# A change to a kernel

A Trainium2 kernel in raw Bass. Each change is traced through the code before it is run; then its result is given, and at the end why.

## The inputs

From the reference program:

~~~python
kernel_name = 'mk_flamingo_gated_d4_seqx_r4_61c94e'
~~~

The reference program's inputs, by name, type and shape:

~~~text
x: float32 [2, 1024, 256]
ctx_1024: float32 [2, 154, 256]
mask_BxS2_bk0: bool [2, 154]
g_xattn: float32 [4]
g_ffn: float32 [4]
L0_xattn_w_q: float32 [256, 256]
L0_xattn_w_k: float32 [256, 256]
L0_xattn_w_v: float32 [256, 256]
L0_ffn_Wr: float32 [256, 8]
L0_ffn_W1: float32 [8, 256, 1024]
L0_ffn_b1: float32 [8, 1024]
L0_ffn_W2: float32 [8, 1024, 256]
L0_ffn_b2: float32 [8, 256]
L1_xattn_ln_x_g: float32 [256]
L1_xattn_ln_x_b: float32 [256]
L1_xattn_ln_l_g: float32 [256]
L1_xattn_ln_l_b: float32 [256]
L1_xattn_q_gamma: float32 [64]
L1_xattn_k_gamma: float32 [64]
L1_xattn_W_q: float32 [256, 256]
L1_xattn_W_kv: float32 [256, 512]
L1_xattn_W_out: float32 [256, 256]
L1_xattn_b_out: float32 [256]
L1_ffn_W1: float32 [8, 256, 512]
L1_ffn_b1: float32 [8, 512]
L1_ffn_W3: float32 [8, 256, 512]
L1_ffn_b3: float32 [8, 512]
L1_ffn_W2: float32 [8, 512, 256]
L1_ffn_b2: float32 [8, 256]
L1_ffn_Wg: float32 [256, 8]
L1_ffn_bg: float32 [8]
L1_ffn_Wf: float32 [256, 256]
L1_ffn_bf: float32 [256]
L2_xattn_w_sim: float32 [768]
L2_xattn_b_sim: float32 [1]
L2_xattn_W_qv: float32 [1024, 256]
L2_xattn_b_qv: float32 [256]
L2_ffn_gate_w: float32 [8, 256]
L2_ffn_gate_b: float32 [8]
L2_ffn_rms_w: float32 [8]
L2_ffn_w1: float32 [8, 256, 512]
L2_ffn_b1: float32 [8, 512]
L2_ffn_w2: float32 [8, 512, 256]
L2_ffn_b2: float32 [8, 256]
L3_xattn_ln_g: float32 [256]
L3_xattn_ln_b: float32 [256]
L3_xattn_Wq: float32 [256, 1024]
L3_xattn_Wkv: float32 [256, 2048]
L3_xattn_Wm: float32 [256, 1024]
L3_xattn_Wo: float32 [1024, 256]
L3_xattn_bo: float32 [256]
L3_ffn_wg: float32 [32, 256]
L3_ffn_w1: float32 [32, 256, 256]
L3_ffn_w2: float32 [32, 256, 256]
L3_ffn_w3: float32 [32, 256, 256]
L3_ffn_sw1: float32 [256, 256]
L3_ffn_sw2: float32 [256, 256]
L3_ffn_sw3: float32 [256, 256]
~~~

## The kernel

This version passes the check below. Parts that the changes do not touch are left out, as marked.

~~~python
from contextlib import ExitStack, contextmanager
import concourse.bass as bass
from concourse import mybir
F32 = mybir.dt.float32
F32R = mybir.dt.float32r
I32 = mybir.dt.int32
U32 = mybir.dt.uint32
ALU = mybir.AluOpType
ACT = mybir.ActivationFunctionType
AX = mybir.AxisListType
P = 128
BATCH, SEQ, D = 2, 1024, 256
# ... lines 13 to 22 left out
    def __init__(self, engine, sem, first=0):
        self.engine, self.sem, self.first, self.n = engine, sem, first, 0
# ... lines 25 to 47 left out
def row_statistics(dve, chip, sem, first, source, twice=False):
# ... lines 49 to 55 left out
def aggregate(dve, sem, first, stats, mean, inv_std, small, twice=False):
# ... lines 57 to 96 left out
    def sb(name, shape, dtype=F32):
        return stack.enter_context(nc.sbuf_tensor(f"{stage}_{name}", shape, dtype))
# ... lines 99 to 101 left out
    def sem(name):
        semaphores.append(nc.alloc_semaphore(name=f"{stage}_{name}"))
        return semaphores[-1]
# ... lines 105 to 113 left out
        sb, _, _ = scope(nc, stack, "chip", clear=False)
# ... lines 115 to 125 left out
        self.before = sb("before", [P, P])
# ... lines 127 to 131 left out
def setup(nc, chip, I):
    with ExitStack() as stack:
        sb, psum, sem = scope(nc, stack, "setup")
# ... lines 135 to 139 left out
        def _(sp):
# ... lines 141 to 144 left out
            sp.dma_start(chip.gates[:, 0:4], I["g_xattn"].partition_broadcast(P)).then_inc(loaded, 16)
            sp.dma_start(chip.gates[:, 4:8], I["g_ffn"].partition_broadcast(P)).then_inc(loaded, 16)
# ... lines 147 to 177 left out
def l0_attention(nc, chip, I):
    with ExitStack() as stack:
        sb, psum, sem = scope(nc, stack, "l0a")
# ... lines 181 to 282 left out
        def _(dve):
# ... lines 284 to 295 left out
            def run(i, more):
# ... lines 297 to 305 left out
                for u in range(BATCH):
                    t = i + u * BATCH_TILES
                    step = Steps(dve, dve_steps, i * 6 + 3 * u)
                    step(dve.reciprocal(factor[:, u:u + 1], total[:, u:u + 1]))
# ... lines 310 to 315 left out
def spread(ap, n):
    return ap.unsqueeze(2).to_broadcast([ap.shape[0], ap.shape[1], n])
# ... lines 318 to 374 left out
def show_slots(dve, step, sem, place, slot, lane, column, lanes, columns, ids, at_column, of_token, at_lane):
# ... lines 376 to 379 left out
    step(dve.tensor_tensor(at_column, spread(column, width), columns.unsqueeze(1).to_broadcast([P, entries, width]), ALU.is_equal))
    step(dve.tensor_tensor(of_token, at_column, spread(ids, width), ALU.mult))
    for n in range(0, entries, TABLE_CHUNK):
        dve.tensor_tensor(at_lane[:, n:n + TABLE_CHUNK, :], spread(lane[:, n:n + TABLE_CHUNK], P),
                          lanes.unsqueeze(1).to_broadcast([P, TABLE_CHUNK, P]), ALU.is_equal).then_inc(sem, 1)
# ... lines 385 to 391 left out
def token_table(dve, step, sums, own, spare, table):
    step(dve.scalar_tensor_tensor(spare, sums, 0.0, own.to_broadcast([P, sums.shape[1]]), ALU.is_equal, ALU.mult))
# ... lines 394 to 419 left out
def mean_offsets(dve, step, chip, offset, p_sums):
    experts = offset.shape[2]
    step(dve.tensor_tensor(offset, spread(chip.mean[:], experts), p_sums.unsqueeze(1).to_broadcast([P, TILES, experts]), ALU.mult))
def l0_ffn(nc, chip, I):
# ... lines 424 to 431 left out
    with ExitStack() as stack:
        sb, psum, sem = scope(nc, stack, "l0f")
# ... lines 434 to 458 left out
        (loaded, b_loaded, b2_loaded, zeroed, rows_kept, constants, norm_steps, b1_turned, b1_kept, routed, exped, chose, ranked, route_steps,
         lanes_shown, inverted, tabled, placed, x_loaded, x_turned, x_kept, h_done, h_kept, y_done, y_kept, y_stored, added, y_free, passed) = (sem(n) for n in (
            "loaded", "b_loaded", "b2_loaded", "zeroed", "rows_kept", "constants", "norm_steps", "b1_turned", "b1_kept", "routed", "exped", "chose", "ranked",
            "route_steps", "lanes_shown", "inverted", "tabled", "placed", "x_loaded", "x_turned", "x_kept", "h_done", "h_kept", "y_done", "y_kept",
            "y_stored", "added", "y_free", "passed"))
# ... lines 464 to 471 left out
        def _(sp):
# ... lines 473 to 482 left out
            sp.dma_start(b2[:], I["L0_ffn_b2"].partition_broadcast(P)).then_inc(b2_loaded, 16)
# ... lines 484 to 530 left out
        def _(pe):
# ... lines 532 to 538 left out
            invert_slots(pe, p_route[:, 384:384 + SLOT_TILES], at_lane[:], of_token[:], lanes_shown).then_inc(inverted, 1)
# ... lines 540 to 549 left out
            with pe.Fori(0, E // 2) as i:
                for u in range(2):
                    pe.wait_ge(w_loaded[u], i * 32 + 32)
                    pe.sem_inc(passed, 1)
# ... lines 554 to 592 left out
        def _(dve):
# ... lines 594 to 608 left out
            step(dve.reciprocal(weight[:], weight[:]))
# ... lines 610 to 621 left out
            dve.wait_ge(inverted, 1)
# ... lines 623 to 643 left out
def l1_ffn(nc, chip, I):
# ... lines 645 to 651 left out
    with ExitStack() as stack:
        sb, psum, sem = scope(nc, stack, "l1f")
# ... lines 654 to 684 left out
        (loaded, b_loaded, b2_loaded, zeroed, rows_kept, constants, norm_steps, b_turned, b_kept, routed, exped, chose,
         ranked, route_steps, lanes_shown, inverted, placed, x_loaded, x_turned, x_kept, h_done, h3_kept, h13_kept,
         h_kept, y_done, y_kept, y_stored, all_stored, y_free, passed, mix_steps, mixed_turned, mixed_kept, out_done,
         added, biased) = (sem(n) for n in (
            "loaded", "b_loaded", "b2_loaded", "zeroed", "rows_kept", "constants", "norm_steps", "b_turned", "b_kept",
            "routed", "exped", "chose", "ranked", "route_steps", "lanes_shown", "inverted", "placed", "x_loaded",
            "x_turned", "x_kept", "h_done", "h3_kept", "h13_kept", "h_kept", "y_done", "y_kept", "y_stored",
            "all_stored", "y_free", "passed", "mix_steps", "mixed_turned", "mixed_kept", "out_done", "added", "biased"))
# ... lines 693 to 705 left out
        def _(sp):
            sp.dma_start(wg[:], I["L1_ffn_Wg"].rearrange("(c p) e -> p c e", p=P)).then_inc(loaded, 16)
            sp.dma_start(bg[:], I["L1_ffn_bg"].partition_broadcast(P)).then_inc(loaded, 16)
            for n, b in enumerate(("L1_ffn_b1", "L1_ffn_b3")):
                sp.dma_start(b13_rows[n * E * FC:(n + 1) * E * FC, :], I[b].rearrange("e (c p) -> (e c) p", p=P)).then_inc(b_loaded, 16)
            sp.dma_start(gbf[:], I["L1_ffn_bf"].partition_broadcast(P)).then_inc(b2_loaded, 16)
            sp.dma_start(b2[:], I["L1_ffn_b2"].partition_broadcast(P)).then_inc(b2_loaded, 16)
# ... lines 713 to 770 left out
        def _(pe):
# ... lines 772 to 778 left out
            invert_slots(pe, p_route[:, 384:384 + SLOT_TILES], at_lane[:], of_token[:], lanes_shown).then_inc(inverted, 1)
# ... lines 780 to 789 left out
            with pe.Fori(0, E // 2) as i:
                for u in range(2):
                    pe.wait_ge(w_loaded[u], i * 48 + 48)
                    pe.sem_inc(passed, 1)
# ... lines 794 to 861 left out
        def _(dve):
# ... lines 863 to 870 left out
            step(dve.tensor_tensor(logits[:], logits[:], bg[:].unsqueeze(1).to_broadcast([P, TILES, E]), ALU.add))
# ... lines 872 to 881 left out
            step(dve.reciprocal(total[:], total[:]))
            step(dve.tensor_tensor(weight[:], weight[:], total[:].unsqueeze(1).to_broadcast([P, K, TILES]), ALU.mult))
# ... lines 884 to 894 left out
            dve.wait_ge(inverted, 1)
            step(dve.tensor_copy(signed[:], p_route[:, 384:384 + SLOT_TILES]))
            step(dve.scalar_tensor_tensor(padding[:], signed[:], 0.0, own[:].to_broadcast([P, SLOT_TILES]), ALU.is_equal, ALU.mult))
# ... lines 898 to 913 left out
            for t in range(0, TILES, 4):
                dve.tensor_tensor(chip.x[:, t:t + 4, :], chip.x[:, t:t + 4, :], gbf[:].unsqueeze(1).to_broadcast([P, 4, D]), ALU.add
# ... lines 916 to 952 left out
def l2_attention(nc, chip, I):
    with ExitStack() as stack:
        sb, psum, sem = scope(nc, stack, "l2a")
# ... lines 956 to 983 left out
        def _(sp):
            sp.dma_start(wsim_rows[:], I["L2_xattn_w_sim"].rearrange("(c p) -> c p", p=P)).then_inc(loaded, 16)
            sp.dma_start(b_sim[:], I["L2_xattn_b_sim"].rearrange("(a d) -> a d", a=1)).then_inc(loaded, 16)
            sp.dma_start(b_qv[:], I["L2_xattn_b_qv"].partition_broadcast(P)).then_inc(loaded, 16)
# ... lines 988 to 1121 left out
        def _(pool):
            pool.wait_ge(gb_made, 1)
            for i in range(STEPS):
                pool.wait_ge(staged, 2 * i + 2)
                pool.tensor_tensor(pair(chip.x, i), pair(chip.x, i), b_qv[:].unsqueeze(1).to_broadcast([P, BATCH, D]), ALU.add
# ... lines 1127 to 1134 left out
        def _(dve):
# ... lines 1136 to 1146 left out
            def scale(i):
                dve.wait_ge(exped, 2 * i + 2)
                step = Steps(dve, scaled, 2 * i)
                step(dve.reciprocal(factor[:, i % 2, :], total[:, i % 2, :]))
# ... lines 1151 to 1200 left out
            step(dve.reciprocal(inv_sums[:], pa[:, 1, 0:BATCH]))
# ... lines 1202 to 1209 left out
def l2_ffn(nc, chip, I):
    E, F = 8, 512
    FC = F // P
    BLOCK = 512
    BLOCKS = TOKENS // BLOCK
    with ExitStack() as stack:
        sb, psum, sem = scope(nc, stack, "l2f")
# ... lines 1217 to 1224 left out
        hidden = sb("hidden", [P, FC, BLOCK])
        hidden_hi, hidden_lo = sb("hidden_hi", [P, 2, FC, BLOCK], F32R), sb("hidden_lo", [P, 2, FC, BLOCK], F32R)
# ... lines 1227 to 1232 left out
        w_hi_made, w_lo_made, x_hi_made, x_lo_made, lo_made, passed = (sem(n) for n in ("w_hi_made", "w_lo_made", "x_hi_made", "x_lo_made", "lo_made", "passed"))
# ... lines 1234 to 1245 left out
        def _(sp):
# ... lines 1247 to 1249 left out
            sp.dma_start(gate_b[:], I["L2_ffn_gate_b"].partition_broadcast(P)).then_inc(loaded, 16)
            sp.dma_start(rms_w[:], I["L2_ffn_rms_w"].partition_broadcast(P)).then_inc(loaded, 16)
# ... lines 1252 to 1258 left out
        def _(pool):
            with pool.Fori(0, E // 2) as i:
                for u in range(2):
                    pool.wait_ge(w_loaded[u], i * 32 + 32)
                    pool.wait_ge(y_done, i * (4 * BLOCKS) + (2 * (u + 1) * BLOCKS + 1))
                    pool.sem_inc(passed, 1)
                    pool.tensor_copy(w_hi[:, u, :, :], w[:, u, :, :]).then_inc(w_hi_made, 1)
        @block.tensor
        def _(pe):
# ... lines 1268 to 1281 left out
            def run(i, more):
                first = more
                def make_hidden(n):
# ... lines 1285 to 1290 left out
                    tokens = slice(b * BLOCK, (b + 1) * BLOCK)
# ... lines 1292 to 1320 left out
        def _(act):
            turn_act(act, chip, turn, p_h)
            act.wait_ge(gate_kept, 3)
            for b in range(BLOCKS):
                tokens = slice(b * BLOCK, (b + 1) * BLOCK)
# ... lines 1326 to 1344 left out
        def _(dve):
# ... lines 1346 to 1355 left out
            for b in range(BLOCKS):
                tokens = slice(b * BLOCK, (b + 1) * BLOCK)
# ... lines 1358 to 1362 left out
            step(dve.tensor_tensor(logits[:], p_s[:, 1, 0:TILES * E].rearrange("p (t e) -> p t e", e=E),
                                   gate_b[:].unsqueeze(1).to_broadcast([P, TILES, E]), ALU.add))
# ... lines 1365 to 1368 left out
            step(dve.tensor_tensor(logits[:], logits[:], rms_w[:].unsqueeze(1).to_broadcast([P, TILES, E]), ALU.mult))
# ... lines 1370 to 1373 left out
            step(dve.tensor_copy(y[:], b2_sum[:].unsqueeze(1).to_broadcast([P, TILES, D])))
# ... lines 1375 to 1400 left out
            step(dve.reciprocal(weight[:], weight[:]))
            step(dve.tensor_scalar(other[:], weight[:], 1e-6, None, ALU.add))
            step(dve.reciprocal(other[:], other[:]))
# ... lines 1404 to 1410 left out
HEAD = 64
KEYS = SEQ + CTX
KEY_CHUNKS = 10
BLOCK = 512
BLOCKS_PER_BATCH = SEQ // BLOCK
# ... lines 1416 to 1419 left out
FIRST_OUT, LAST_OUT = ("o0", "o1", "o2", "o3"), ("o4", "o5", "o6", "o7")
OWN_FIRST, OWN_LAST = ("e0", "e1", "e2", "e3"), ("e4", "e5", "e6", "e7")
def key_chunk(c):
    if c < BATCH_TILES:
        return c * P, P
    row, rows = CHUNKS[c - BATCH_TILES]
    return SEQ + row, rows
def part_columns(part):
    if part == "kc":
        return slice(SEQ, KEYS)
    return slice(int(part[1]) * BLOCK, (int(part[1]) + 1) * BLOCK)
def head_rows(h):
    return (slice(0, HEAD), slice(HEAD, P)) if h == 0 else (slice(HEAD, P), slice(0, HEAD))
def extra_rows(h):
    return slice(HEAD, HEAD + 8) if h == 0 else slice(0, 8)
def second_rows(h):
    return slice(0, HEAD + 8) if h == 0 else slice(0, P)
class Uses:
    def __init__(self, names, done, read, maxima):
        self.names, self.done, self.read, self.maxima = names, done, read, maxima
    def bank(self, name):
        return self.names.index(name) % 2
    def done_with(self, name):
        return self.done + (self.names.index(name) + 1)
    def read_before(self, name):
        return self.read + self.names.index(name) // 2
    def read_with(self, name):
        return self.read + (self.names.index(name) // 2 + 1)
class Attention:
    def __init__(self, sb, psum, sem, projected, gate, split=False, out_t=None):
        self.gate, self.split = gate, split
        self.lag = 4 if split else 2
        self.slots_together = 1 if split else 2
        self.pt_slots = 5 if split else 4
        self.exp_slots = 4
        self.prepares = 8 if split else 7
        self.q1 = sb("q1", [P, 2, 2, SEQ], F32R)
        self.q2 = sb("q2", [P, 2, 2, SEQ], F32R)
        self.k1 = sb("k1", [P, 2, 2, KEYS], F32R)
        self.k2 = sb("k2", [P, 2, 2, KEYS], F32R)
        self.v = sb("v", [P, 2, KEY_CHUNKS, 2, HEAD + 1], F32R if split else F32)
        self.pt = sb("pt", [P, 4, BLOCK])
        if split:
            self.v_lo = sb("v_lo", [P, 2, KEY_CHUNKS, 2, HEAD + 1], F32R)
            self.pt_hi, self.pt_lo = sb("pt_hi", [P, self.pt_slots, BLOCK], F32R), sb("pt_lo", [P, self.pt_slots, BLOCK], F32R)
            self.v_kept, self.lo_made = sem("v_kept"), sem("lo_made")
# ... lines 1466 to 1474 stand in the diff
        self.first_banks = (banks[:, 0:3, :], banks[:, 3:6, :])
        self.side = psum("side", [P, 2, 512])
        self.side_read = [sem("side_read0"), sem("side_read1")]
# ... lines 1478 to 1486 stand in the diff
            self.order = list(Q_PARTS + V_PARTS + FIRST_OUT + ("nA",) + LAST_OUT + ("nB",))
        else:
            self.order = list(FIRST_OUT + ("nA",) + LAST_OUT + ("nB",))
        self.prologue = Uses(self.first_order, 0, 0, 0)
    def uses_before(self, unit):
        first, each = len(self.first_order), len(self.order)
        return unit * each + first, unit * (each // 2) + first // 2
    def cycle(self, unit):
        done, read = self.uses_before(unit)
        return Uses(self.order, done, read, unit * 16 + 16)
    def last(self, unit):
        done, read = self.uses_before(unit)
        return Uses(list(FIRST_OUT + LAST_OUT + OWN_FIRST), done, read, 0)
    def epilogue(self, unit):
        done, read = self.uses_before(unit)
        return Uses(list(OWN_LAST), done + 12, read + 6, 0)
class Projection:
    def __init__(self, pe, act, dve, kept, keys_ready, w_out_ready, w_out):
        self.pe, self.act, self.dve, self.kept, self.keys_ready = pe, act, dve, kept, keys_ready
        self.w_out_ready, self.w_out = w_out_ready, w_out
class Mask:
    def __init__(self, row, ones, columns):
        self.row, self.ones, self.columns = row, ones, columns
def attention_prepare(pool, chip, a):
    ones = lambda ap: pool.memset(ap.bitcast(F32), 1.0).then_inc(a.prepared, 1)
    zeros = lambda ap: pool.memset(ap.bitcast(F32), 0.0).then_inc(a.prepared, 1)
    ones(a.k2[HEAD:HEAD + 8, :, 0, :])
    zeros(a.k2[0:HEAD, :, 1, :])
    zeros(a.q2[0:HEAD, :, 1, :])
    pool.wait_ge(a.prepared, 2)
    ones(a.k2[0:8, :, 1, :])
    ones(a.v[:, :, :, :, HEAD:HEAD + 1])
    if a.split:
        zeros(a.v_lo[:, :, :, :, HEAD:HEAD + 1])
    zeros(a.out_t[:, 1, :])
    pool.tensor_scalar(a.minus[:], chip.ident[0:8, 0:8], -1.0, None, ALU.mult).then_inc(a.prepared, 1)
def is_first(unit):
    return isinstance(unit, int) and unit == 0
def number(unit, g):
    return unit * GROUPS + (g + 1)
def side_pe(pe, chip, a, uses, name, unit, u, project):
    bank = a.side[:, uses.bank(name), :]
    if not (isinstance(unit, int) and uses is a.prologue and uses.read_before(name) == 0):
        pe.wait_ge(a.side_read[uses.bank(name)], uses.read_before(name))
    if name[0] == "n":
        h = "AB".index(name[1])
        pe.wait_ge(a.maxed, uses.maxima + 8 * (h + 1))
        ins = pe.transpose(bank[0:8, 0:P], a.maxima[:, h * 8:h * 8 + 8], chip.ident[:])
    elif name[0] == "o":
        t = int(name[1])
        if t == 0:
            pe.wait_ge(a.ot_done, number(unit, -3) + 3)
            project.w_out_ready(pe, unit, u)
        if t == 4:
            pe.wait_ge(a.ot_done, number(unit, -1) + 3)
        ins = pe.matmul(bank[:, 0:D], a.out_t[:, 1 - u, t * P:(t + 1) * P], project.w_out(unit), start=True, stop=True)
    elif name[0] == "e":
        t = int(name[1])
        if t % 4 == 0:
            pe.wait_ge(a.ot_done, number(unit, 1 if t == 0 else 3) + 3)
            project.w_out_ready(pe, unit + 1, 1 - u)
        ins = pe.matmul(bank[:, 0:D], a.out_t[:, u, t * P:(t + 1) * P], project.w_out(unit + 1), start=True, stop=True)
# ... lines 1549 to 1551 left out
def scores_pe(pe, a, unit, u, n, mask, uses, project):
# ... lines 1553 to 1562 left out
    for c in range(3):
        at, end = c * BLOCK, min((c + 1) * BLOCK, KEYS)
# ... lines 1565 to 1584 left out
def attention_pe(pe, chip, a, unit, u, uses, project, mask=None, following=True):
    slots = side_slots(bool(a.parts))
    pe.wait_ge(a.k_doubled, unit * 96 + 96)
    before = uses.read
# ... lines 1589 to 1592 left out
    def multiply_values(unit, u, n):
        b, h, c = n // 20, (n // 10) % 2, n % 10
        row, rows = key_chunk(c)
        if a.split:
# ... lines 1597 to 1599 left out
        if c == 0:
            pe.wait_ge(a.o_kept, number(unit, n // 10))
        slot = n % a.pt_slots
        parts = ((a.v, a.pt_hi), (a.v_lo, a.pt_hi), (a.v, a.pt_lo)) if a.split else ((a.v, a.pt),)
        for k, (v, pt) in enumerate(parts):
            ins = pe.matmul(a.o_bank[0:HEAD + 1, :], v[0:rows, u, c, h, :], pt[0:rows, slot, :],
                            start=c == 0 and k == 0, stop=c == KEY_CHUNKS - 1 and k == len(parts) - 1)
        ins.then_inc(a.pv_done, 1)
    def multiply_keys(n):
# ... lines 1609 to 1611 left out
        queries = slice(b * BLOCK, (b + 1) * BLOCK)
# ... lines 1613 to 1624 left out
    for at in range(0, SLOTS_OF_UNIT, a.slots_together):
# ... lines 1626 to 1630 left out
        for n in together:
            if n >= a.lag:
                multiply_values(unit, u, n - a.lag)
            elif not is_first(unit):
                multiply_values(unit - 1, 1 - u, SLOTS_OF_UNIT + n - a.lag)
    if not following:
        for n in range(SLOTS_OF_UNIT - a.lag, SLOTS_OF_UNIT):
            multiply_values(unit, u, n)
def attention_act(act, a, unit, u, uses, scale, project, mask=None, following=True):
    slots = side_slots(bool(a.parts))
    for n in range(SLOTS_OF_UNIT):
        b, h, c = n // 20, (n // 10) % 2, n % 10
        row, rows = key_chunk(c)
        act.wait_ge(a.pv_done, unit * SLOTS_OF_UNIT + (n + 1))
        act.wait_ge(a.st_done, unit * SLOTS_OF_UNIT + (n + 1))
        if n % 10 == a.lag and n > 10:
            keep_group(act, a, unit, n // 10 - 1)
        if n == a.lag and not is_first(unit):
            keep_group(act, a, unit - 1, GROUPS - 1)
        bias = mask.columns[0:rows, u * 2 + c - 8:u * 2 + c - 7] if mask is not None and c >= 8 else 0.0
        if a.split:
# ... lines 1652 to 1662 left out
def keep_group(act, a, unit, g):
    act.wait_ge(a.pv_done, unit * SLOTS_OF_UNIT + (10 * (g + 1) + a.pt_slots))
    act.wait_ge(a.ot_done, number(unit, g) + 1)
    act.copy(a.out[0:HEAD + 1, g % 2, :], a.o_bank[0:HEAD + 1, :]).then_inc(a.o_kept, 1)
def keep_part_act(act, a, uses, name, unit, u):
# ... lines 1668 to 1671 left out
    if name[0] == "v":
        j = int(name[1])
        for c in (2 * j, 2 * j + 1):
            _, rows = key_chunk(c)
            ins = act.copy(a.v[0:rows, u, c, :, 0:HEAD],
                           bank[0:rows, (c % 2) * P:(c % 2 + 1) * P].rearrange("p (h d) -> p h d", h=2))
        ins.then_inc(a.v_kept if a.split else a.side_read[uses.bank(name)], 1)
        return
    to, columns = (a.q1 if name[0] == "q" else a.k1), part_columns(name)
    for h in range(2):
        hi, _ = head_rows(h)
        act.copy(to[hi, u, h, columns], bank[hi, 0:columns.stop - columns.start]).then_inc(a.hi_kept, 1)
def keep_part_dve(dve, a, uses, name, unit, u):
    bank = a.side[:, uses.bank(name), :]
    if name[0] == "n":
        h = "AB".index(name[1])
        dve.wait_ge(a.side_done, uses.done_with(name))
        dve.tensor_tensor(a.q2[extra_rows(h), u, h, :].rearrange("p (t q) -> p t q", q=P),
                          bank[0:8, 0:P].unsqueeze(1).to_broadcast([8, 8, P]), spread(a.minus[:], P), ALU.mult
                          ).then_inc(a.side_read[uses.bank(name)], 1)
        return
    if name[0] == "v" and a.split:
        j = int(name[1])
        dve.wait_ge(a.v_kept, unit * 5 + (j + 1))
        for c in (2 * j, 2 * j + 1):
            _, rows = key_chunk(c)
            ins = dve.tensor_tensor(a.v_lo[0:rows, u, c, :, 0:HEAD],
                                    bank[0:rows, (c % 2) * P:(c % 2 + 1) * P].rearrange("p (h d) -> p h d", h=2),
                                    a.v[0:rows, u, c, :, 0:HEAD].bitcast(F32), ALU.subtract)
        ins.then_inc(a.side_read[uses.bank(name)], 1)
    if name not in Q_PARTS:
        return
    columns = part_columns(name)
    dve.wait_ge(a.hi_kept, unit * 10 + 2 * (Q_PARTS.index(name) + 1))
    for h in range(2):
        hi, other = head_rows(h)
        source = a.q1 if name[0] == "q" else a.k1
        out = a.q2[hi, u, h, columns] if name[0] == "q" else a.k1[other, u, h, columns]
        ins = dve.tensor_tensor(out, bank[hi, 0:columns.stop - columns.start], source[hi, u, h, columns].bitcast(F32), ALU.subtract)
    ins.then_inc(a.side_read[uses.bank(name)], 1)
def add_output(dve, chip, a, uses, name, u):
    t = int(name[1]) + u * BATCH_TILES
    dve.wait_ge(a.side_done, uses.done_with(name))
    dve.scalar_tensor_tensor(chip.x[:, t, :], a.side[:, uses.bank(name), 0:D], a.gate, chip.x[:, t, :],
                             ALU.mult, ALU.add).then_inc(a.side_read[uses.bank(name)], 1)
def largest(dve, a, unit, n):
    banks = a.s_bank if unit is not None else a.first_banks[n % 2]
    dve.wait_ge(a.scored, (n + 1) if unit is None else unit * 16 + (n + 1))
    dve.tensor_reduce(a.maxima[:, n:n + 1], banks.rearrange("p a b -> p (a b)")[:, 0:KEYS], AX.X, ALU.max).then_inc(a.maxed, 1)
# ... lines 1721 to 1729 stand in the diff
                if name[0] in "oe":
                    add_output(dve, chip, a, uses, name, 1 - u if name[0] == "o" else u)
                else:
                    keep_part_dve(dve, a, uses, name, unit + 1, 1 - u)
        if following:
            if project.dve is not None:
                project.dve(dve, unit + 1, 1 - u, n)
            for m in range(16):
                if score_slot(m) == n:
                    largest(dve, a, unit + 1, m)
        if a.split:
            slot, rows = n % a.pt_slots, key_chunk(n % 10)[1]
# ... lines 1742 to 1767 stand in the diff
    for g in range(GROUPS - 1):
        scale_group(pool, a, number(unit, g), g, u)
# ... lines 1770 to 1783 stand in the diff
        act.mul(a.out[0:HEAD, 1, n * P:(n + 1) * P], chip.ones[0:HEAD, :], 0.0)
        ins = act.copy(a.out[HEAD:HEAD + 1, 1, n * P:(n + 1) * P], chip.ones[HEAD:HEAD + 1, :])
    ins.then_inc(a.o_kept, 1)
# ... lines 1787 to 1793 stand in the diff
        scale_group(pool, a, k, 3, 1)
def double_parts(sp, a, unit, u):
    for j, name in enumerate(Q_PARTS):
        sp.wait_ge(a.hi_kept, unit * 10 + 2 * (j + 1))
        columns = part_columns(name)
        for h in range(2):
            hi, other = head_rows(h)
            if name[0] == "q":
                sp.dma_start(a.q1[other, u, h, columns].bitcast(F32), a.q1[hi, u, h, columns].bitcast(F32)).then_inc(a.q_doubled, 16)
            else:
                sp.dma_start(a.k2[hi, u, h, columns].bitcast(F32), a.k1[hi, u, h, columns].bitcast(F32)).then_inc(a.k_doubled, 16)
def first_maxima_pe(pe, chip, a, project, mask=None):
    for name in a.parts:
        side_pe(pe, chip, a, a.prologue, name, 0, 0, project)
    for h in range(2):
        for m in range(8):
            scores_pe(pe, a, None, 0, 8 * h + m, mask, a.prologue, project)
        side_pe(pe, chip, a, a.prologue, "n" + "AB"[h], 0, 0, project)
    pe.wait_ge(a.prepared, a.prepares)
def first_maxima_dve(dve, a):
    for h in range(2):
        for m in range(8):
            largest(dve, a, None, 8 * h + m)
        dve.wait_ge(a.prepared, a.prepares)
        keep_part_dve(dve, a, a.prologue, "n" + "AB"[h], 0, 0)
def attention_units(engine, pairs, cycle):
    units = BATCH * pairs
    cycle(0, 0, True)
    if pairs > 2:
        with engine.Fori(0, pairs - 2) as i:
            cycle(i * BATCH + 1, 1, True)
            cycle(i * BATCH + 2, 0, True)
    cycle(units - 3, 1, True)
    cycle(units - 2, 0, True)
    cycle(units - 1, 1, False)
BIAS_STEPS = TILES // 2
def add_bias_pool(pool, chip, turn, gb_made, gb):
    pool.wait_ge(gb_made, 1)
    pool.wait_ge(turn.staged, TILES)
    for t in range(0, TILES, 2):
        pool.tensor_tensor(chip.x[:, t:t + 2, :], chip.x[:, t:t + 2, :], gb.unsqueeze(1).to_broadcast([P, 2, D]), ALU.add
                           ).then_inc(gb_made, 1)
def l1_attention(nc, chip, I):
    PAIRS = 2
    INNER = 2 * HEAD * PAIRS
    HEADS = 2 * PAIRS
    CT = 2 * BATCH
    SCALE = HEAD ** -0.5
    OFF = 1e30
    with ExitStack() as kept_stack:
        sb, _, sem = scope(nc, kept_stack, "l1a")
# ... lines 1845 to 1852 left out
        with ExitStack() as stack:
# ... lines 1854 to 1878 left out
            def _(sp):
                for k, name in enumerate(("ln_x_g", "ln_x_b", "ln_l_g", "ln_l_b")):
                    sp.dma_start(rows_in[2 * k:2 * k + 2, :], I["L1_xattn_" + name].rearrange("(c p) -> c p", p=P)).then_inc(loaded, 16)
                for k, name in enumerate(("q_gamma", "k_gamma")):
                    for h in range(2):
                        sp.dma_start(rows_in[8 + k:9 + k, h * HEAD:(h + 1) * HEAD],
                                     I["L1_xattn_" + name].rearrange("(a d) -> a d", a=1)).then_inc(loaded, 16)
                sp.dma_start(mask_bytes[:], I["mask_BxS2_bk0"].rearrange("b c -> (b c)").rearrange("(a d) -> a d", a=1)).then_inc(loaded, 16)
                sp.dma_start(gb[:], I["L1_xattn_b_out"].partition_broadcast(P)).then_inc(loaded, 16)
# ... lines 1888 to 2002 left out
            def _(dve):
# ... lines 2004 to 2021 left out
                def add_squares(n):
# ... lines 2023 to 2025 left out
                    dve.tensor_reduce(sums[0:rows, n, first // HEAD:2 * HEADS],
                                      squares[0:rows, n % 2, first:2 * INNER].rearrange("p (h d) -> p h d", d=HEAD), AX.X, ALU.add
                                      ).then_inc(reduced, 1)
                def find_roots(half_of):
# ... lines 2030 to 2032 left out
                    step(dve.tensor_scalar(part(sums), part(sums), HEAD * 1e-16, None, ALU.max))
                    inverse_root(dve, step, part(inv), part(sums), 1.0 / HEAD, 0.0, (part(value), part(half)))
                def scale_tile(n):
# ... lines 2036 to 2038 left out
                    part = qk[0:rows, t, first:2 * INNER].rearrange("p (h d) -> p h d", d=HEAD)
                    dve.tensor_tensor(part, part, spread(inv[0:rows, n, first // HEAD:2 * HEADS], HEAD), ALU.mult).then_inc(scaled, 1)
# ... lines 2041 to 2049 left out
        with ExitStack() as stack:
            sb, psum, sem = scope(nc, stack, "l1a2")
            a = Attention(sb, psum, sem, projected=False, gate=chip.gates[:, 1:2],
                                  out_t=chip.xn[:, 0:8, :].rearrange("p (u t) d -> p u (t d)", u=2))
# ... lines 2054 to 2061 left out
            def keep_hi_act(act, unit, u, n):
                if 2 <= n < 7:
                    name = Q_PARTS[n - 2]
                    to = a.q1 if name[0] == "q" else a.k1
                    for h in range(2):
                        hi, _ = head_rows(h)
                        act.copy(to[hi, u, h, part_columns(name)], source_of(name, unit // 2, u)[hi]).then_inc(a.hi_kept, 1)
                if n == 7:
                    for h in range(2):
                        at = unit // 2 * P + h * HEAD
                        act.copy(a.v[:, u, 0:8, h, 0:HEAD], v_all[:, u * 8:u * 8 + 8, at:at + HEAD])
                        for c in range(2):
                            rows = CHUNKS[c][1]
                            act.copy(a.v[0:rows, u, 8 + c, h, 0:HEAD], v_all[0:rows, TILES + 2 * u + c, at:at + HEAD])
            def keep_lo_dve(dve, unit, u, n):
                if not 2 <= n < 7:
                    return
                name = Q_PARTS[n - 2]
                dve.wait_ge(a.hi_kept, unit * 10 + 2 * (n - 1))
                for h in range(2):
                    hi, other = head_rows(h)
                    columns = part_columns(name)
                    hi_values = (a.q1 if name[0] == "q" else a.k1)[hi, u, h, columns].bitcast(F32)
                    out = a.q2[hi, u, h, columns] if name[0] == "q" else a.k1[other, u, h, columns]
                    ins = dve.tensor_tensor(out, source_of(name, unit // 2, u)[hi], hi_values, ALU.subtract)
                ins.then_inc(lo_kept, 1)
            project = Projection(
                pe=None, act=keep_hi_act, dve=keep_lo_dve, kept=None,
                keys_ready=lambda pe, unit, uses: pe.wait_ge(lo_kept, unit * 5 + 5),
                w_out_ready=lambda pe, unit, u: None,
                w_out=lambda unit: wo[:, max(unit - 1, 0) // 2, :])
            uses_of = lambda unit, following: (a.cycle if following else a.last)(unit)
            @block.tensor
            def _(pe):
                pe.sem_inc(a.pv_done, a.pt_slots)
                pe.wait_ge(wo_loaded, 16)
                first_maxima_pe(pe, chip, a, project, mask)
                attention_units(pe, PAIRS, lambda unit, u, following: attention_pe(
                    pe, chip, a, unit, u, uses_of(unit, following), project, mask, following))
                last = BATCH * PAIRS - 1
                for name in OWN_LAST:
                    side_pe(pe, chip, a, a.epilogue(last), name, last, 1, project)
            @block.scalar
            def _(act):
                attention_start_act(act, chip, a)
                for n in range(8):
                    keep_hi_act(act, 0, 0, n)
                attention_units(act, PAIRS, lambda unit, u, following: attention_act(
                    act, a, unit, u, uses_of(unit, following), SCALE, project, mask, following))
            @block.vector
            def _(dve):
                for n in range(8):
                    keep_lo_dve(dve, 0, 0, n)
                first_maxima_dve(dve, a)
                attention_units(dve, PAIRS, lambda unit, u, following: attention_dve(
                    dve, chip, a, unit, u, uses_of(unit, following), project, following))
                attention_end(None, dve, None, a, BATCH * PAIRS - 1)
                for name in OWN_LAST:
                    add_output(dve, chip, a, a.epilogue(BATCH * PAIRS - 1), name, 1)
            @block.gpsimd
# ... lines 2122 to 2128 stand in the diff
            @block.sync
            def _(sp):
                double_parts(sp, a, 0, 0)
                attention_units(sp, PAIRS, lambda unit, u, following: attention_sync(sp, a, unit, u, following))
                attention_end(sp, None, None, a, BATCH * PAIRS - 1)
def l3_attention(nc, chip, I):
    PAIRS = 8
    INNER = 2 * HEAD * PAIRS
    SCALE = HEAD ** -0.5
    with ExitStack() as stack:
        sb, psum, sem = scope(nc, stack, "l3a")
        w = sb("w", [P, 4, DC, P])
        wo = sb("wo", [P, D])
        ln_rows, ln = sb("ln_rows", [2 * DC, P]), sb("ln", [P, 2 * DC])
        gb = sb("gb", [P, D])
        a = Attention(sb, psum, sem, projected=True, gate=chip.gates[:, 3:4], split=True)
        turn = TurnSemaphores(sem, "t")
        loaded, norm_steps, gb_made, ln_turned, ln_kept, w_loaded, wo_loaded = (sem(n) for n in (
            "loaded", "norm_steps", "gb_made", "ln_turned", "ln_kept", "w_loaded", "wo_loaded"))
        block = stack.enter_context(nc.Block())
        def load_weights(sp, pair):
            for k, (name, at) in enumerate((("L3_xattn_Wq", 0), ("L3_xattn_Wkv", 0), ("L3_xattn_Wkv", INNER), ("L3_xattn_Wm", 0))):
                sp.dma_start(w[:, k, :, :], I[name].rearrange("(c p) n -> p c n", p=P)[:, :, bass.ds(pair * P + at, P)]).then_inc(w_loaded, 16)
        def load_w_out(sp, pair):
            sp.dma_start(wo[:], I["L3_xattn_Wo"][bass.ds(pair * P, P), :]).then_inc(wo_loaded, 16)
        def project_pe(pe, bank, name, unit, u):
            if name == "q0" and u == 0:
                first = isinstance(unit, int) and unit == 0
                pe.wait_ge(w_loaded, 64 if first else unit * 32 + 96)
            base = u * SEQ
            if name[0] == "v":
                for chunk in (2 * int(name[1]), 2 * int(name[1]) + 1):
                    at, rows = key_chunk(chunk)
                    out = bank[0:rows, (chunk % 2) * P:(chunk % 2 + 1) * P]
                    for c in range(DC):
                        tokens = chip.xt[:, c, base + at:base + at + rows] if at < SEQ else \
                            chip.ctxt[:, c, u * CTX + at - SEQ:u * CTX + at - SEQ + rows]
                        ins = pe.matmul(out, tokens, w[:, 2 if at < SEQ else 3, c, :], start=c == 0, stop=c == DC - 1)
                return ins
            k = {"q": 0, "k": 1}[name[0]]
            if name == "kc":
                out, source, at, k = bank[:, 0:CTX], chip.ctxt, u * CTX, 3
            else:
                out, source, at = bank[:, 0:BLOCK], chip.xt, base + int(name[1]) * BLOCK
            for c in range(DC):
                ins = pe.matmul(out, w[:, k, c, :], source[:, c, at:at + out.shape[1]], start=c == 0, stop=c == DC - 1)
            return ins
# ... lines 2176 to 2183 left out
        def _(sp):
            sp.dma_start(ln_rows[0:DC, :], I["L3_xattn_ln_g"].rearrange("(c p) -> c p", p=P)).then_inc(loaded, 16)
            sp.dma_start(ln_rows[DC:2 * DC, :], I["L3_xattn_ln_b"].rearrange("(c p) -> c p", p=P)).then_inc(loaded, 16)
            sp.dma_start(gb[:], I["L3_xattn_bo"].partition_broadcast(P)).then_inc(loaded, 16)
# ... lines 2188 to 2208 left out
            cycle(BATCH * PAIRS - 1, 1, False, None)
            attention_end(sp, None, None, a, BATCH * PAIRS - 1)
        @block.tensor
        def _(pe):
            pe.sem_inc(a.pv_done, a.pt_slots)
            pe.wait_ge(loaded, 48)
            pe.transpose(a.side[:, 0, 0:2 * DC], ln_rows[:], chip.ident[0:2 * DC, 0:2 * DC]).then_inc(ln_turned, 1)
            turn_pe(pe, chip, turn, a.banks)
            pe.wait_ge(turn.turned_read, TILES)
            pe.wait_ge(wo_loaded, 16)
            first_maxima_pe(pe, chip, a, project)
            attention_units(pe, PAIRS, lambda unit, u, following: attention_pe(
                pe, chip, a, unit, u, (a.cycle if following else a.last)(unit), project, following=following))
            last = BATCH * PAIRS - 1
            for name in OWN_LAST:
                side_pe(pe, chip, a, a.epilogue(last), name, last, 1, project)
        @block.scalar
        def _(act):
            attention_start_act(act, chip, a)
            act.wait_ge(ln_turned, 1)
            act.copy(ln[:], a.side[:, 0, 0:2 * DC]).then_inc(ln_kept, 1)
            act.wait_ge(ln_kept, 1)
            turn_act(act, chip, turn, a.banks, scale=ln[:, 0:DC], bias=ln[:, DC:2 * DC])
            for name in a.parts:
                keep_part_act(act, a, a.prologue, name, 0, 0)
            attention_units(act, PAIRS, lambda unit, u, following: attention_act(
                act, a, unit, u, (a.cycle if following else a.last)(unit), SCALE, project, following=following))
        @block.vector
        def _(dve):
            row_statistics(dve, chip, norm_steps, 0, chip.x, twice=True)
            normalize_dve(dve, chip, turn, chip.x)
            dve.wait_ge(loaded, 48)
            dve.tensor_scalar(gb[:], gb[:], a.gate, None, ALU.mult).then_inc(gb_made, 1)
            dve.sem_inc(a.lo_made, a.exp_slots)
            for name in a.parts:
                keep_part_dve(dve, a, a.prologue, name, 0, 0)
            first_maxima_dve(dve, a)
            dve.wait_ge(gb_made, 1 + BIAS_STEPS)
            attention_units(dve, PAIRS, lambda unit, u, following: attention_dve(
                dve, chip, a, unit, u, (a.cycle if following else a.last)(unit), project, following=following))
            attention_end(None, dve, None, a, BATCH * PAIRS - 1)
            for name in OWN_LAST:
                add_output(dve, chip, a, a.epilogue(BATCH * PAIRS - 1), name, 1)
        @block.gpsimd
        def _(pool):
            attention_prepare(pool, chip, a)
# ... lines 2255 to 2261 stand in the diff
def l3_ffn(nc, chip, I, out):
    E, F, K = 32, 256, 4
    G, KEPT_GROUPS = 8, 4
    FC = F // P
    CAP = TOKENS * K * 5 // (E * 4)
    PIECES = ((0, P), (P, P), (2 * P, CAP - 2 * P))
    PIECE_COLUMNS, WHOLE = len(PIECES), 2
    REST = PIECES[WHOLE][1]
    PAIRS, AT_ONCE = E // 2, 4
    TABLE = E * PIECE_COLUMNS
    ENTRIES = TILES * K
    COLUMN_CHUNK = 16
    FAR = 65536.0
    TAKEN, NEVER = -4.0, -9.0
    TOKEN_AT, WEIGHTS_AT, ROW = D, D + 4, D + 4 + E
    rows = nc.dram_tensor("l3f_rows", [TOKENS + PIECE_COLUMNS * P, ROW], F32, kind="Internal").ap()
    sums = nc.dram_tensor("l3f_sums", [TOKENS + PIECE_COLUMNS * P, D], F32, kind="Internal").ap()
    with ExitStack() as stack:
        sb, psum, sem = scope(nc, stack, "l3f")
        wg_rows, wg = sb("wg_rows", [E, D]), sb("wg", [P, DC, E])
        sw1, sw3, sw2 = sb("sw1", [P, DC, F]), sb("sw3", [P, DC, F]), sb("sw2", [P, FC, D])
        w1, w3, w2 = sb("w1", [P, 2, DC, F]), sb("w3", [P, 2, DC, F]), sb("w2", [P, 2, FC, D])
        empty = sb("empty", [P, PIECE_COLUMNS, ROW])
        x_ext = sb("x_ext", [P, TILES, ROW])
        probs = sb("probs", [P, TILES, E])
        scores, chosen = sb("scores", [P, TILES, E]), sb("chosen", [P, TILES, E])
        open_scores, left_scores = sb("open_scores", [P, TILES, E + K]), sb("left_scores", [P, TILES, E + K])
        groups, left_groups = sb("groups", [P, TILES, G + K]), sb("left_groups", [P, TILES, G + K])
        largest_groups, largest_scores, places = (sb(n, [P, TILES, 8]) for n in ("largest_groups", "largest_scores", "places"))
        closed = sb("closed", [P, TILES, G])
        restart, bases, rank, upto = (sb(n, [P, E, TILES]) for n in ("restart", "bases", "rank", "upto"))
        best, total = sb("best", [P, TILES]), sb("total", [P, TILES])
        slot, lane, column_of = (sb(n, [P, TILES, K], I32) for n in ("slot", "lane", "column_of"))
        lanes, columns, ids, own = sb("lanes", [P, P], I32), sb("columns", [P, TABLE], I32), sb("ids", [P, TILES]), sb("own", [P, TABLE])
        of_token = sb("of_token", [P, ENTRIES, TABLE], F32R)
        at_lane = sb("at_lane", [P, ENTRIES, P], F32R)
        spare, table = sb("spare", [P, TABLE]), sb("table", [P, TABLE + 2 * PIECE_COLUMNS], I32)
        in_index, rest_index = sb("in_index", [P, 2, WHOLE], I32), sb("rest_index", [P, PAIRS], I32)
        rest_weight, rest_tile = sb("rest_weight", [REST, 2, PAIRS]), sb("rest_tile", [P, D])
        token_index, row_weight = sb("token_index", [P, 2, PIECE_COLUMNS], I32), sb("row_weight", [P, 2, WHOLE])
        z_silu, z_hidden = (chip.xn[:, n:n + 4, :].rearrange("p (f a) d -> p f (a d)", f=FC) for n in (0, 4))
        x_rows, xt = sb("x_rows", [P, 2, WHOLE, ROW]), sb("xt", [P, 2, DC, CAP])
        silu, hidden, y_rows = sb("silu", [P, FC, CAP]), sb("hidden", [P, FC, CAP]), sb("y_rows", [P, 2, 3, D])
        rest_flat = at_lane[:].bitcast(F32).rearrange("p n l -> p (n l)")[:, 0:PAIRS * ROW]
        rest_rows = rest_flat.rearrange("p (i r) -> p i r", r=ROW)
        p_xt, p_h, p_y = psum("p_xt", [P, DC, 512]), psum("p_h", [P, 4, 512]), psum("p_y", [P, 2, 512])
        turn = TurnSemaphores(sem, "t")
        (loaded, s_loaded, zeroed, constants, norm_steps, wg_turned, wg_kept, routed, exped, chose, ranked,
         route_steps, rows_kept, columns_shown, tokens_shown, lanes_shown, inverted, tabled, indexed, z_done,
         z_silu_kept, z_kept, z_out, z_added, x_turned, xt_kept, h_done, silu_kept, h_kept, y_done, y_kept, y_free,
         summed, based, copied, meta_kept, weighed, probs_kept, taken) = (sem(n) for n in (
            "loaded", "s_loaded", "zeroed", "constants", "norm_steps", "wg_turned", "wg_kept", "routed", "exped",
            "chose", "ranked", "route_steps", "rows_kept", "columns_shown", "tokens_shown", "lanes_shown", "inverted",
# ... lines 2315 to 2320 left out
        rest_indexed, rest_ready, rest_kept, passed = sem("rest_indexed"), sem("rest_ready"), sem("rest_kept"), sem("passed")
# ... lines 2322 to 2423 left out
        def _(pe):
# ... lines 2425 to 2477 left out
            ins.then_inc(inverted, 1)
# ... lines 2479 to 2481 left out
            def turn_rows(e, u, i):
                pe.wait_ge(x_loaded[u], i * (16 * WHOLE) + 16 * WHOLE)
                pe.wait_ge(rest_kept, i + 1)
                pe.sem_inc(passed, 1)
# ... lines 2486 to 2518 left out
        def _(act):
# ... lines 2520 to 2539 left out
            def run(e, u, i, more):
# ... lines 2541 to 2544 left out
                if more and u == 0:
                    act.wait_ge(x_turned, e + 2)
                    act.wait_ge(rest_ready, i + 2)
                    act.sem_inc(passed, 1)
# ... lines 2549 to 2558 left out
        def _(dve):
# ... lines 2560 to 2572 left out
            step(dve.reciprocal(total[:], total[:]))
# ... lines 2574 to 2599 left out
            step(dve.tensor_tensor(open_scores[:, :, 0:E].rearrange("p t (g n) -> p t g n", g=G), scores[:].rearrange("p t (g n) -> p t g n", g=G),
                                   closed[:].unsqueeze(3).to_broadcast([P, TILES, G, E // G]), ALU.subtract))
# ... lines 2602 to 2607 left out
            step(dve.reciprocal(total[:], total[:]))
# ... lines 2609 to 2626 left out
            for n in range(0, ENTRIES, COLUMN_CHUNK):
                dve.tensor_tensor(of_token[:, n:n + COLUMN_CHUNK, :], spread(flat_column[:, n:n + COLUMN_CHUNK], TABLE),
                                  columns[:].unsqueeze(1).to_broadcast([P, COLUMN_CHUNK, TABLE]), ALU.is_equal).then_inc(columns_shown, 1)
                for m in range(n, n + COLUMN_CHUNK, TABLE_CHUNK):
                    dve.tensor_tensor(at_lane[:, m:m + TABLE_CHUNK, :], spread(flat_lane[:, m:m + TABLE_CHUNK], P),
                                      lanes[:].unsqueeze(1).to_broadcast([P, TABLE_CHUNK, P]), ALU.is_equal).then_inc(lanes_shown, 1)
            shared_add(1)
            shared_mult(2)
            dve.wait_ge(inverted, 1)
# ... lines 2636 to 2653 left out
            def run(e, u, i, more):
# ... lines 2655 to 2665 left out
                dve.sem_inc(passed, 1)
# ... lines 2667 to 2705 left out
~~~

## The check

Each version is built for the chip and then run in the instruction-level simulator with its race detector on. The run must end, and the outputs must be finite and agree with the reference within bounds. A version can fail by a data race, a semaphore race, a deadlock, NaN or inf, wrong values, a read of memory that it has not written, or a refusal by the build. The simulator fills memory that was never written with NaN and refuses most reads of bytes that still belong to an earlier tile.

## Change 1, to the kernel above

~~~diff
--- before.py
+++ after.py
@@ -1466,9 +1466,7 @@
         self.maxima = sb("maxima", [P, 16])
         self.minus = sb("minus", [8, 8])
         self.out = sb("out", [P, 2, BLOCK])
-        self.totals = sb("totals", [P, BLOCK // P])
-        self.inverse = sb("inverse", [1, BLOCK])
-        self.shared = sb("shared", [P, BLOCK])
+        self.shared = sb("shared", [HEAD, 2, BLOCK])
         self.out_t = sb("out_t", [P, 2, SEQ]) if out_t is None else out_t
         self.banks = banks = psum("banks", [P, 6, 512])
         self.s_bank, self.st_bank, self.o_bank = banks[:, 0:3, :], banks[:, 3:5, :], banks[:, 5, :]
@@ -1478,9 +1476,8 @@
         self.prepared, self.side_done, self.hi_kept = sem("prepared"), sem("side_done"), sem("hi_kept")
         self.q_doubled, self.k_doubled = sem("q_doubled"), sem("k_doubled")
         self.scored, self.maxed, self.st_done, self.exped = sem("scored"), sem("maxed"), sem("st_done"), sem("exped")
-        self.pv_done, self.o_kept, self.moved = sem("pv_done"), sem("o_kept"), sem("moved")
-        self.inverted, self.returned, self.row_returned = sem("inverted"), sem("returned"), sem("row_returned")
-        self.spread_done, self.ot_done, self.passed = sem("spread_done"), sem("ot_done"), sem("passed")
+        self.pv_done, self.o_kept = sem("pv_done"), sem("o_kept")
+        self.inverted, self.spread_out, self.ot_done, self.passed = sem("inverted"), sem("spread_out"), sem("ot_done"), sem("passed")
         self.parts = Q_PARTS + V_PARTS if projected else ()
         self.first_order = list(self.parts + ("nA", "nB"))
         if projected:
@@ -1721,9 +1718,9 @@
 def attention_dve(dve, chip, a, unit, u, uses, project, following=True):
     slots = side_slots(bool(a.parts))
     for n in range(SLOTS_OF_UNIT):
-        if n == 12:
+        if n == a.lag + 1:
             invert_group(dve, a, number(unit, -1), 3)
-        if n > 10 and n % 10 == (7 if a.split else 6):
+        if n > 10 and n % 10 == a.lag + 1:
             invert_group(dve, a, number(unit, n // 10 - 1), n // 10 - 1)
         for name, slot in slots.items():
             if slot == n and name in uses.names:
@@ -1742,26 +1739,19 @@
             dve.wait_ge(a.exped, unit * SLOTS_OF_UNIT + (n + 1 + 2))
             dve.tensor_tensor(a.pt_lo[0:rows, slot, :], a.pt[0:rows, n % 4, :], a.pt_hi[0:rows, slot, :].bitcast(F32),
                               ALU.subtract).then_inc(a.lo_made, 1)
-def move_totals(sp, a, k, g):
-    sp.wait_ge(a.o_kept, k + 1)
-    sp.dma_start(a.totals[:], a.out[HEAD:HEAD + 1, g % 2, :]).then_inc(a.moved, 16)
+def spread_inverse(sp, a, k, g):
     sp.wait_ge(a.inverted, k + 1)
-    sp.wait_ge(a.spread_done, k + 1)
-    sp.dma_start(a.inverse[:], a.totals[:]).then_inc(a.returned, 16)
-    sp.wait_ge(a.returned, k * 16 + 16)
-    sp.sem_inc(a.row_returned, 1)
+    sp.dma_start(a.shared[:, g % 2, :], a.out[HEAD:HEAD + 1, g % 2, :].to_broadcast([HEAD, BLOCK])).then_inc(a.spread_out, 16)
 def invert_group(dve, a, k, g):
-    dve.wait_ge(a.moved, k * 16 + 16)
-    dve.reciprocal(a.totals[:], a.totals[:]).then_inc(a.inverted, 1)
+    dve.wait_ge(a.o_kept, k + 1)
+    totals = a.out[HEAD:HEAD + 1, g % 2, :]
+    dve.reciprocal(totals, totals).then_inc(a.inverted, 1)
 def scale_group(pool, a, k, g, parity):
     pool.wait_ge(a.ot_done, k + 2)
-    pool.wait_ge(a.returned, k * 16 + 16)
     pool.sem_inc(a.passed, 1)
-    pool.partition_broadcast(a.shared[0:HEAD, :], a.inverse[:], channels=HEAD).then_inc(a.spread_done, 1)
-    pool.wait_ge(a.spread_done, k + 2)
-    pool.sem_inc(a.passed, 1)
+    pool.wait_ge(a.spread_out, k * 16 + 16)
     b, (hi, _) = g // 2, head_rows(g % 2)
-    pool.tensor_tensor(a.out_t[hi, parity, b * BLOCK:(b + 1) * BLOCK], a.out[0:HEAD, g % 2, :], a.shared[0:HEAD, :],
+    pool.tensor_tensor(a.out_t[hi, parity, b * BLOCK:(b + 1) * BLOCK], a.out[0:HEAD, g % 2, :], a.shared[:, g % 2, :],
                        ALU.mult).then_inc(a.ot_done, 1)
 def attention_pool(pool, a, unit, u):
     scale_group(pool, a, number(unit, -1), 3, 1 - u)
@@ -1770,14 +1760,14 @@
 def attention_sync(sp, a, unit, u, following=True, extra=None):
     if following:
         double_parts(sp, a, unit + 1, 1 - u)
-    move_totals(sp, a, number(unit, -1), 3)
-    move_totals(sp, a, number(unit, 0), 0)
+    spread_inverse(sp, a, number(unit, -1), 3)
+    spread_inverse(sp, a, number(unit, 0), 0)
     if extra is not None:
         extra("v4")
-    move_totals(sp, a, number(unit, 1), 1)
+    spread_inverse(sp, a, number(unit, 1), 1)
     if extra is not None:
         extra("o7")
-    move_totals(sp, a, number(unit, 2), 2)
+    spread_inverse(sp, a, number(unit, 2), 2)
 def attention_start_act(act, chip, a):
     act.sem_inc(a.exped, 2)
     for n in range(BLOCK // P):
@@ -1787,7 +1777,7 @@
 def attention_end(sp, dve, pool, a, last):
     k = number(last, 3)
     if sp is not None:
-        move_totals(sp, a, k, 3)
+        spread_inverse(sp, a, k, 3)
     if dve is not None:
         invert_group(dve, a, k, 3)
     if pool is not None:
@@ -2122,7 +2112,6 @@
             def _(pool):
                 attention_prepare(pool, chip, a)
                 pool.wait_ge(a.prepared, a.prepares)
-                pool.sem_inc(a.spread_done, 1)
                 pool.sem_inc(a.ot_done, 2)
                 attention_units(pool, PAIRS, lambda unit, u, following: attention_pool(pool, a, unit, u))
                 attention_end(None, None, pool, a, BATCH * PAIRS - 1)
@@ -2255,7 +2244,6 @@
             add_bias_pool(pool, chip, turn, gb_made, gb[:])
             pool.wait_ge(gb_made, 1 + BIAS_STEPS)
             pool.wait_ge(a.prepared, a.prepares)
-            pool.sem_inc(a.spread_done, 1)
             pool.sem_inc(a.ot_done, 2)
             attention_units(pool, PAIRS, lambda unit, u, following: attention_pool(pool, a, unit, u))
             attention_end(None, None, pool, a, BATCH * PAIRS - 1)
~~~

### Trace

1. Hunks in order.
- `Attention.__init__`: `totals`, `inverse` and `shared [P, BLOCK]` go; `shared` becomes `[HEAD, 2, BLOCK]`.
- Semaphores: `moved`, `returned`, `row_returned` and `spread_done` go; `spread_out` arrives.
- `attention_dve`: group 3 of the previous unit is inverted at `n == a.lag + 1`, the others at `n % 10 == a.lag + 1`.
- `move_totals` becomes `spread_inverse`: one DMA from row 64 of `a.out` to 64 partitions of `a.shared[:, g % 2, :]`.
- `invert_group` waits on `o_kept` and works in place on that row.
- `scale_group` loses the broadcast and two waits, and waits on `spread_out`.
- `attention_sync` and `attention_end` call the new helper; the starting increments of `spread_done` go in both layers.

2. Space and shapes. Per partition the old three buffers hold 4 + 512 + 512 floats; the new one holds 1024 floats, slightly less. `a.out[64:65, g % 2, :]` is [1, 512], broadcast to [64, 512], and the destination slice is [64, 512]. A DMA source may repeat, and only dim 0 steps partitions here. The scale takes `a.out[0:64]` and `a.shared[0:64]`, both starting at partition 0, SBUF only, so Pool may read them. The reciprocal is fp32 on one partition starting at 64. Nothing illegal appears in these operands.

3. First contents. With k = `number(0, -1)` = 0 and g = 3, the slot is 1. `attention_start_act` writes `a.out[0:HEAD, 1, ...]` as zeros and `a.out[HEAD:HEAD + 1, 1, ...]` as ones, then raises `o_kept` to 1. The inverse is 1 and the product 0. Every byte is written before `dve.wait_ge(a.o_kept, k + 1)` passes, so no unwritten memory is read.

4. Is `a.out` overwritten too early? `keep_group` for k waits `ot_done >= k + 1`. `ot_done` starts at 2 and scale j raises it to j + 3, so the wait means scale k - 2 is finished. That is the previous user of slot g % 2. For k = 3 (g = 2, slot 0), it waits for 4, scale 1. Scale 1 waited for `spread_out`, so provided that count really stands for DMA 1, the row is also free. The write of `a.shared` by DMA 3 follows `inverted >= 4`, hence `o_kept >= 4`, hence scale 1. Reuse distance two is covered, on condition that the count is sound.

5. Does the earlier inversion deadlock? In layer 1 lag is 2: ACT keeps group 0 at n = 12 and DVE inverts at n = 13. ACT's keep needs products through n = 9, which PE issues in the pair {10, 11} as values 8 and 9. Values 10 at PE step 12 need `o_kept >= 4u + 2`, ACT's own keep at 12. ACT's keep needs scale k - 2, whose inversion is earlier in DVE's order. For group 3 ACT keeps at n = 2 of the next unit and DVE inverts at 3. In layer 3 lag is 4: keep at 14, invert at 15; previous group keep at 4, invert at 5. DVE waits only for an ACT action at a smaller n. SP's `double_parts` stands before spread -1 as it stood before the move. The final unit's group 3 is kept by left-out lines. No cycle shows in the printed waits.

6. Pool neighbours. `wait_ge(ot_done, k + 2)` orders each scale after the previous one; `wait_ge(spread_out, 16k + 16)` then leads to the DMA, to `inverted`, to `o_kept`. The ACT-written rows 0..63 are ordered through that chain. PE reads of `out_t[:, 1 - u]` for an earlier unit precede products of the current unit on PE, and MATMULs complete in program order, so `pv_done` covers them before the new write.

7. Does `spread_out` identify its DMA? Each spread adds 16. Take unit 0, layer 1.
- DMA 1 (g = 0): SP waits `inverted >= 2`, issues to slot 0, counts 17..32 once DMA 0 is complete.
- DMA 2 (g = 1): SP waits `inverted >= 3`, issues to slot 1.
- Scale 1 on Pool waits `spread_out >= 32`.
What makes DMA 2 wait for DMA 1's completion? `inverted >= 3` needs `o_kept >= 3`. That keep (k = 2) waits `ot_done >= 3`, which is scale 0 and DMA 0 only. Nothing there involves scale 1.

8. Could PE supply the missing order? `o0` waits `ot_done >= 4u - 2 + 3` = 1, `o4` waits 3 in unit 0; neither reaches 4, which scale 1 produces. The first PE wait beyond that is `e0` in the last unit, 4u + 5 in its own unit, after group 1. DVE between n = 13 and 23 waits on side and score counts, none fed by scale 1. SP has no `extra` in layer 1, so `spread_inverse(..., 0)` is directly followed by `spread_inverse(..., 1)`. No printed wait closes the gap.

9. Was it closed before? Old `moved` for k was waited by `invert_group`, and SP waited `inverted >= k + 1` in the same call. Old `returned` was waited by SP itself: `sp.wait_ge(a.returned, k * 16 + 16)`. Both waits went with the removed block. The old code therefore never had two DMAs of one of these semaphores in flight; the new code may.

10. Does SP's queue order save it? The Trainium skill's DMA page says completion is not FIFO per issuing engine, and that two DMAs in flight on one semaphore can let the lower wait pass on the later one's increments. Here DMA 2's parts can fill `spread_out` to 32 while DMA 1 still has parts to land. Both have 64 rows in the destination, but the 16 engines finish independently. Ten slots of work usually separate them, yet that is timing and not an order.

11. Middle and last trips. In the loop, k = 4u + 1 and 4u + 2 repeat the pattern; so do 4u + 2 and 4u + 3, since keep 4u + 3 needs only scale 4u + 1. In the last unit, DMA 16 (`attention_end`) and DMA 15 in layer 1 repeat it, with keep 16 depending only on scale 14. Layer 3 has `extra("v4")` and `extra("o7")` between; their bodies are left out, but layer 1 meets the problem earlier.

12. Ranking. Shapes, space, first contents and reuse distance hold; no deadlock or numeric error was found. The unclosed place is `pool.wait_ge(a.spread_out, k * 16 + 16)`, which increments of spread k or k + 1 can meet. Stale rows of `a.shared` would be a consequence, but the ambiguous wait comes first. The remaining doubt is whether the detector treats same-queue DMAs as ordered. The forecast is a semaphore race in layer 1.

Verdict before the run: it fails with a semaphore race (chance of passing: 24 in 100).

### Result

The version was refused by the build.

~~~text
ValueError: Cannot broadcast partition dimension for SBTensorHandle or PSumTensorHandle
  line 1811, in attention_units: cycle(0, 0, True)
  line 2121, in <lambda>: attention_units(sp, PAIRS, lambda unit, u, following: attention_sync(sp, a, unit, u, following))
  line 1763, in attention_sync: spread_inverse(sp, a, number(unit, -1), 3)
  line 1744, in spread_inverse: sp.dma_start(a.shared[:, g % 2, :], a.out[HEAD:HEAD + 1, g % 2, :].to_broadcast([HEAD, BLOCK])).then_inc(a.spread_out, 16)
~~~

## Trying a fix

The build refuses `to_broadcast([HEAD, BLOCK])` in `spread_inverse`, first reached through `attention_sync` in unit 0. `a.out[HEAD:HEAD + 1, g % 2, :]` is [1, 512] in SBUF; expanding its dim 0 to 64 asks for a partition broadcast, which the message forbids. The line came with `spread_inverse`, so both layers share it. The repair repeats the row in a later dim: `unsqueeze(1)` gives [1, 1, 512], expanded to [1, 64, 512], with as many elements as the [64, 512] destination. The deleted `move_totals` already copied [1, 512] into [P, 4]. Steps 7 to 10 also hold: SP may issue spread k + 1 before spread k lands on `spread_out`. SP therefore waits for each completion, followed by its own increment, as the deleted code did.

~~~diff
--- before.py
+++ after.py
@@ -1479,4 +1479,5 @@
         self.pv_done, self.o_kept = sem("pv_done"), sem("o_kept")
         self.inverted, self.spread_out, self.ot_done, self.passed = sem("inverted"), sem("spread_out"), sem("ot_done"), sem("passed")
+        self.row_spread = sem("row_spread")
         self.parts = Q_PARTS + V_PARTS if projected else ()
         self.first_order = list(self.parts + ("nA", "nB"))
@@ -1742,5 +1743,8 @@
 def spread_inverse(sp, a, k, g):
     sp.wait_ge(a.inverted, k + 1)
-    sp.dma_start(a.shared[:, g % 2, :], a.out[HEAD:HEAD + 1, g % 2, :].to_broadcast([HEAD, BLOCK])).then_inc(a.spread_out, 16)
+    sp.dma_start(a.shared[:, g % 2, :],
+                 a.out[HEAD:HEAD + 1, g % 2, :].unsqueeze(1).to_broadcast([1, HEAD, BLOCK])).then_inc(a.spread_out, 16)
+    sp.wait_ge(a.spread_out, k * 16 + 16)
+    sp.sem_inc(a.row_spread, 1)
 def invert_group(dve, a, k, g):
     dve.wait_ge(a.o_kept, k + 1)
~~~

Dim 0 of the source keeps its one partition, and the destination still steps partitions in dim 0, so the refusal should go. SP's wait orders every later spread after the counted increments, and it depends only on a DMA already issued, so it adds no cycle. One semaphore is added where the change removed several. The main risk is that the build requires equal shapes or cannot pair [1, 64, 512] with [64, 512]; an earlier DVE inversion could also hide a fault. Chance of passing: 72 in 100.

The patched version passed the check.

The run confirms that both layers build and pass with the repeat in dim 1; it was not made on a chip. The patch cures the refusal. SP's wait also gives up any overlap of successive spreads, and no run tested it or the `row_spread` increment alone, so neither is proven needed. "Steps 7 to 10 also hold" is too broad: in step 8, `o0` in unit 1 already waits for `ot_done` 5.

## Why change 1 failed

An on-chip operand takes its partitions from dim 0 alone, so a repeat may sit only in a later dim; the refusal of a widened dim 0 is known here from the build's message. Before the change no DMA widened the row: `move_totals` copied equal element counts, and Pool's `partition_broadcast` filled the 64 partitions. The refusal came while SP's code was traced, so the refused version tested no semaphore count.

On a chip. The build refuses this version, so no program exists and nothing reaches a chip.

The trace in hindsight. Step 2 went wrong. It noted "broadcast to [64, 512]" and "A DMA source may repeat, and only dim 0 steps partitions here", then concluded "Nothing illegal appears in these operands." It took the permission to repeat a source as covering the partition dim. Step 12 repeats the error when it says that shapes hold. Step 8's false sentence bears neither on the refusal nor on the gap that it argues for unit 0, since `o0` in unit 1 comes after unit 0.

The printed code gave the hint. On-chip uses such as `bg[:].unsqueeze(1).to_broadcast([P, TILES, E])` keep dim 0 and widen a later one. Broadcasts across partitions used `partition_broadcast`: on DRAM inputs in DMAs, and on Pool in the removed line.

Steps 7 to 12 named a semaphore race on `spread_out`. No run showed it, because the build stopped first. The patched version does not have it: SP waits for `k * 16 + 16` before it can issue the next spread, so an increment of spread k + 1 is ordered after all those that the wait of scale k counts.

To carry over. When a change applies `to_broadcast` to an SBUF or PSUM operand, as a DMA source or otherwise, compare dim 0 before and after it. It must stay the partition count of the slice, with the repeat in a later dim.
